# Two layers of attention and mixture-of-experts feed-forward over four sequences

A Trainium2 kernel in Tile, and a series of changes to it. Each change is traced through the code, then its result is given.

The kernel runs two attention and feed-forward layers over four batches of 512 tokens, with weights and activations in SBUF pools and matmul results in PSUM tags. In the second attention layer, `prepare1` returns a dictionary of numbered steps for a batch, each a part `pe`, which issues matmuls except in `sizes`, and a `rest`, which drains PSUM on ScalarE or VectorE where `pe` filled it and may go on to GpSimd. Its `project` step splits an fp32 projection into three bf16 parts, sends them by DMA to DRAM tiles of pool `a1d`, and `operands1` loads them back for the score matmuls. Pool `a1q` gives each tag one slot unless the `tile` call names another count. Instructions passed through `pin`, as in `mm1`, `act1` and `vec1`, keep program order; everything else is ordered by tracked reads and writes of tiles and by the release of slots.

## The inputs

The reference program's inputs, by name, type and shape:

~~~text
L0_attn_x: float32 [4, 512, 128]
L0_attn_Wq: float32 [128, 1024]
L0_attn_Wk: float32 [128, 1024]
L0_attn_Wv: float32 [128, 1024]
L0_attn_Wo: float32 [1024, 128]
L0_attn_betas: float32 [1, 16, 1, 64]
L0_attn_memory0: float32 [1, 16, 64, 64]
L0_attn_z0: float32 [1, 16, 1, 64]
L0_ffn_Wr: float32 [128, 8]
L0_ffn_Wg: float32 [8, 128, 64]
L0_ffn_Wu: float32 [8, 128, 64]
L0_ffn_Wd: float32 [8, 64, 128]
L0_ffn_Sg: float32 [128, 128]
L0_ffn_Su: float32 [128, 128]
L0_ffn_Sd: float32 [128, 128]
L0_ffn_expert_bias: float32 [8]
L1_attn_Wq: float32 [128, 128]
L1_attn_bq: float32 [128]
L1_attn_Wk: float32 [128, 128]
L1_attn_bk: float32 [128]
L1_attn_Wv: float32 [128, 128]
L1_attn_bv: float32 [128]
L1_attn_Wo: float32 [128, 128]
L1_attn_bo: float32 [128]
L1_attn_phase_modulators: float32 [16, 16]
L1_attn_interference_weights: float32 [16]
L1_ffn_wg1: float32 [128, 32]
L1_ffn_bg1: float32 [32]
L1_ffn_wg2: float32 [32, 8]
L1_ffn_w_in: float32 [8, 128, 256]
L1_ffn_w_out: float32 [8, 256, 128]
~~~

## The kernel

This version passes the check below. Parts that the changes do not touch are left out, as marked.

~~~python
import math
from contextlib import ExitStack
import numpy as np
import concourse.bass as bass
import concourse.tile as tile
from concourse import bass_isa, mybir
from concourse.masks import make_identity
from concourse._compat import with_exitstack
F32 = mybir.dt.float32
I32 = mybir.dt.int32
BF16 = mybir.dt.bfloat16
U32 = mybir.dt.uint32
AF = mybir.ActivationFunctionType
ALU = mybir.AluOpType
AX = mybir.AxisListType
PSUM = bass.MemoryType.PSUM
P = 128
B, S, D = 4, 512, 128
NT = 16
EPS = 1e-5
H0, DK, LSEG = 16, 64, 64
NEG = -1e30
SUM_MIN, SUM_MAX = 1e-25, 1e30
CUT = 600.0
# ... lines 25 to 27 left out
WC = 8
KERR = 2.7e-18 * 1000000.0
SCALE1 = 1.0 / math.sqrt(D1)
COS_IS_ONE = 2.0**-13
A = 0.325
LIMIT = 0.65
NF = 3
POLY = 6
STRIP = 50
ROWS1 = 65
MEET = (((0, 0), (0, 1), (1, 0), (1, 1)), ((0, 2), (2, 0), (1, 2), (2, 1)))
MAGIC = 1.5 * 2.0**23
TWO_PI = 6.283185
def channel_weights():
    s = LIMIT * np.cos((np.arange(161) + 0.5) * np.pi / 161)
    a = (1 - np.cos((np.arange(81) + 0.5) * np.pi / 81)) / 2
    parts = [np.exp(f * A * s) for f in (1, 2, 3)] + [s * s, s, np.ones_like(s)]
    c = np.linalg.lstsq(np.stack(parts, 1), np.exp(np.outer(s, a)), rcond=1e-15)[0]
    return np.polynomial.chebyshev.chebfit(2 * a - 1, c.T, POLY).T
def bc(ap, axis, n):
    shape = list(ap.shape)
    return ap.unsqueeze(axis).to_broadcast(shape[:axis] + [n] + shape[axis:])
class Kernel:
    def __init__(self, ctx, tc, ins, out):
        self.ctx, self.tc, self.nc, self.i, self.out = ctx, tc, tc.nc, ins, out
    def tiles_of(self, x, n):
        b, g, p = n // 4, (n // 2) % 2, n % 2
        return x[b].rearrange("(g q p t) d -> g p q t d", g=2, q=32, p=2, t=4)[g, p]
    def load_first(self, pool, pool_attn):
# ... lines 57 to 60 left out
        self.wr = pool.tile([P, NE], F32, name="wr")
        nc.gpsimd.dma_start(out=self.wr, in_=i["L0_ffn_Wr"])
        self.ebias = pool.tile([P, NE], F32, name="ebias")
        nc.gpsimd.dma_start(out=self.ebias, in_=i["L0_ffn_expert_bias"].partition_broadcast(P))
        self.sg = pool.tile([P, 128], F32, name="sg")
        nc.gpsimd.dma_start(out=self.sg, in_=i["L0_ffn_Sg"])
        self.su = pool.tile([P, 128], F32, name="su")
        nc.gpsimd.dma_start(out=self.su, in_=i["L0_ffn_Su"])
        self.sd = pool.tile([P, D], F32, name="sd")
        nc.gpsimd.dma_start(out=self.sd, in_=i["L0_ffn_Sd"])
        self.wg = pool.tile([P, NE, F0], F32, name="wg")
        nc.sync.dma_start(out=self.wg, in_=i["L0_ffn_Wg"].rearrange("e d f -> d e f"))
        self.wu = pool.tile([P, NE, F0], F32, name="wu")
        nc.sync.dma_start(out=self.wu, in_=i["L0_ffn_Wu"].rearrange("e d f -> d e f"))
        self.wd = pool.tile([P, NE // 2, D], F32, name="wd")
# ... lines 76 to 79 left out
        for w in ("Wq", "Wk", "Wv"):
            t = pool_attn.tile([P, H0 * DK], F32, name=f"l0{w}")
            nc.sync.dma_start(out=t, in_=i[f"L0_attn_{w}"])
            self.wqkv.append(t)
        self.wo = pool_attn.tile([P, H0, D], F32, name="l0wo")
# ... lines 85 to 90 left out
        self.gate = pool_attn.tile([P, 4, 2, DK], F32, name="gate")
# ... lines 92 to 97 left out
    def load_memory(self, pool):
# ... lines 99 to 102 left out
        for k in range(3):
            t = pool.tile([P, 4, 2, 2, DK + 1], F32, name=f"mz{k}")
# ... lines 105 to 111 left out
        self.cap = pool.tile([P, 2, LSEG], F32, name="cap")
# ... lines 113 to 120 left out
    def load_memory_any(self, pool):
        nc, i = self.nc, self.i
        self.mz0 = pool.tile([P, 4, 2, DK + 1], F32, name="mz0")
# ... lines 124 to 130 left out
        self.mask = pool.tile([P, LSEG], F32, name="mask")
# ... lines 132 to 138 left out
    def load_second_any(self, pool, keep):
        nc, i = self.nc, self.i
        for w in ("q", "k"):
            t = pool.tile([P, 4, 4, 32], F32, name=f"l1w{w}")
# ... lines 143 to 146 left out
            bt = pool.tile([P, 4], F32, name=f"l1b{w}")
# ... lines 148 to 152 left out
        self.wv = pool.tile([P, D], F32, name="l1wv")
        nc.sync.dma_start(out=self.wv, in_=i["L1_attn_Wv"])
        self.bv = pool.tile([P, D], F32, name="l1bv")
        nc.gpsimd.dma_start(out=self.bv, in_=i["L1_attn_bv"].partition_broadcast(P))
        self.w1["o"] = keep.tile([P, D], F32, name="l1wo")
        nc.sync.dma_start(out=self.w1["o"], in_=i["L1_attn_Wo"])
    def load_second(self, pool):
        nc, i = self.nc, self.i
        self.w1, self.b1, self.wt, self.bt = {}, {}, {}, {}
        for w in ("q", "k", "v"):
            self.w1[w] = pool.tile([P, D], F32, name=f"l1w{w}")
            nc.sync.dma_start(out=self.w1[w], in_=i[f"L1_attn_W{w}"])
            flat = pool.tile([P, D], F32, name=f"l1b{w}f")
            nc.gpsimd.dma_start(out=flat, in_=i[f"L1_attn_b{w}"].partition_broadcast(P))
            self.wt[w] = pool.tile([P, D], F32, name=f"l1w{w}t")
            self.bt[w] = pool.tile([P, D], F32, name=f"l1b{w}t")
# ... lines 169 to 173 left out
            if w != "v":
                self.b1[w] = pool.tile([P, 1], F32, name=f"l1b{w}")
                nc.gpsimd.dma_start(out=self.b1[w], in_=i[f"L1_attn_b{w}"].unsqueeze(1))
        self.b1["o"] = pool.tile([P, D], F32, name="l1bo")
        nc.gpsimd.dma_start(out=self.b1["o"], in_=i["L1_attn_bo"].partition_broadcast(P))
        self.pm = pool.tile([P, WL, H1], F32, name="pm")
# ... lines 180 to 182 left out
        self.iw = pool.tile([P, WL], F32, name="iw")
# ... lines 184 to 186 left out
        self.pm_hw = pool.tile([P, 2], F32, name="pm_hw")
        self.iw_hw = pool.tile([P, 1], F32, name="iw_hw")
        phases = i["L1_attn_phase_modulators"].rearrange("w (q m o) -> o q w m", o=2, q=4)
        self.wo_rep = pool.tile([P, 4, D], F32, name="wo_rep")
# ... lines 191 to 202 left out
    def load_experts(self, pool):
        nc, i = self.nc, self.i
        self.wg1 = pool.tile([P, G1], F32, name="wg1")
        nc.gpsimd.dma_start(out=self.wg1, in_=i["L1_ffn_wg1"])
        self.bg1 = pool.tile([G1, 1], F32, name="bg1")
        nc.gpsimd.dma_start(out=self.bg1, in_=i["L1_ffn_bg1"].unsqueeze(1))
        self.wg2 = pool.tile([G1, NE], F32, name="wg2")
        nc.gpsimd.dma_start(out=self.wg2, in_=i["L1_ffn_wg2"])
        self.w_in = pool.tile([P, NE, HF], F32, name="w_in")
        nc.sync.dma_start(out=self.w_in, in_=i["L1_ffn_w_in"].rearrange("e d h -> d e h"))
        self.w_out = pool.tile([P, NE, 2, D], F32, name="w_out")
# ... lines 214 to 217 left out
    def layernorm(self, pool, psum, layer):
        nc = self.nc
        mv = pool.tile([P, NT, 2], F32, name=f"mv{layer}")
        for n in range(NT):
            st = pool.tile([P, 6], F32, name=f"st{layer}_{n}", tag="st", bufs=3)
            nc.vector.bn_stats(st, self.x[:, n, :])
            nc.vector.bn_aggr(mv[:, n, :], st)
        rstd = pool.tile([P, NT], F32, name=f"rstd{layer}")
        nc.scalar.activation(rstd, mv[:, :, 1], AF.Sqrt, bias=self.eps)
        nc.vector.reciprocal(rstd, rstd)
        xnT = self.top.tile([P, NT, P], F32, name=f"xnT{layer}", tag="xnT")
        for b in range(B):
            pt = psum.tile([P, 4, P], F32, name=f"lnt{layer}_{b}", tag="t", bufs=2)
            for k in range(4):
                n = b * 4 + k
                xn = pool.tile([P, D], F32, name=f"xn{layer}_{n}", tag="xn", bufs=4)
# ... lines 234 to 240 left out
    def top_two(self, pool, vals, layer):
        nc = self.nc
        top = pool.tile([P, NT, 8], F32, name=f"top{layer}")
        idx = pool.tile([P, NT, 8], U32, name=f"idx{layer}")
# ... lines 245 to 247 left out
        idf = pool.tile([P, NT, 2], F32, name=f"idf{layer}")
        nc.vector.tensor_copy(idf, idx[:, :, 0:2])
        at = []
        for k in range(2):
            m = pool.tile([P, NT, NE], F32, name=f"at{layer}_{k}")
# ... lines 253 to 257 left out
    def pin(self, ins):
        return self.tc.keep_in_program_order(ins)
    def mm1(self, *args, **kw):
        return self.pin(self.nc.tensor.matmul(*args, **kw))
    def act1(self, *args, **kw):
        return self.pin(self.nc.scalar.activation(*args, **kw))
    def vec1(self, ins):
        return self.pin(ins)
    def ffn0(self, xnT):
        nc, tc = self.nc, self.tc
        g0 = self.top.tile([P, NT, D], F32, name="g0", tag="g")
        with tc.tile_pool(name="f0", bufs=1) as pool, tc.tile_pool(
            name="f0p", bufs=1, space=PSUM
        ) as psum:
            lp = psum.tile([P, NT, NE], F32, name="lp0", tag="sh")
# ... lines 273 to 276 left out
            lg = pool.tile([P, NT, NE], F32, name="lg0")
            nc.vector.tensor_tensor(lg, lp, bc(self.ebias, 1, NT), ALU.add)
            top, at = self.top_two(pool, lg, 0)
            ex = pool.tile([P, NT], F32, name="ex")
            nc.vector.tensor_tensor(ex, top[:, :, 1], top[:, :, 0], ALU.subtract)
            nc.scalar.activation(ex, ex, AF.Exp)
            p1 = pool.tile([P, NT], F32, name="p1")
            nc.vector.tensor_scalar_add(p1, ex, 1.0)
            nc.vector.reciprocal(p1, p1)
            p2 = pool.tile([P, NT], F32, name="p2")
            nc.vector.tensor_mul(p2, ex, p1)
            rw = pool.tile([P, NT, NE], F32, name="rw")
# ... lines 289 to 291 left out
            for b in range(B):
                toks = xnT[:, b * 4 : b * 4 + 4, :]
                def glu(w_gate, w_up, name):
                    pg = psum.tile([P, 4, P], F32, name=f"pg{name}", tag="pg", bufs=2)
                    pu = psum.tile([P, 4, P], F32, name=f"pu{name}", tag="pu", bufs=2)
                    nc.tensor.matmul(pg, lhsT=w_gate, rhs=toks, start=True, stop=True)
                    nc.tensor.matmul(pu, lhsT=w_up, rhs=toks, start=True, stop=True)
                    h = pool.tile([P, 4, P], F32, name=f"h{name}", tag="h", bufs=3)
                    nc.scalar.activation(h, pg, AF.Silu)
                    nc.vector.tensor_mul(h, h, pu)
                    return h
                acc = pool.tile([P, 4, D], F32, name=f"acc0_{b}", tag="acc", bufs=2)
                h = glu(self.sg, self.su, f"s{b}")
                sh = psum.tile([P, 4, D], F32, name=f"sh{b}", tag="sh")
# ... lines 306 to 310 left out
                for j in range(NE // 2):
# ... lines 312 to 316 left out
                    for r in range(2):
                        e, half = 2 * j + r, slice(r * 64, r * 64 + 64)
                        eo = psum.tile([P, 4, D], F32, name=f"eo{b}_{e}", tag=f"eo{r}")
# ... lines 320 to 332 left out
    def attn0(self, xnT, g0):
        nc, tc = self.nc, self.tc
        halves = [slice(0, 64), slice(64, 128)]
        self.sums0 = self.late.tile([P, 2, 2, 4], F32, name="sums0")
        nc.vector.memset(self.sums0, 1.0)
        with tc.tile_pool(name="a0", bufs=2) as pool, tc.tile_pool(
            name="a0p", bufs=1, space=PSUM
        ) as psum:
            nc.scalar.activation(self.gate, self.gate, AF.Sigmoid)
            gate2 = pool.tile([P, 4, 2, DK], F32, name="gate2", bufs=1)
            nc.vector.tensor_scalar(gate2, self.gate, -1.0, 1.0, ALU.mult, ALU.add)
            vone = []
            for k in range(3):
                t = pool.tile([P, 4, 2, DK + 1], F32, name=f"vone{k}", bufs=1)
# ... lines 347 to 349 left out
            def wide(name):
                return psum.tile([P, 2, S], F32, name=name, tag="w", bufs=3)
            def narrow(name):
                return psum.tile([P, S], F32, name=name, tag="t", bufs=2)
            def project(h):
                if h >= 2 * B:
                    return []
                qkv[h] = dst = [
                    pool.tile([P, 32, 64], F32, name=f"pj{h}_{wi}", tag=f"pj{wi}")
                    for wi in range(3)
                ]
                def chunk(wi, cq):
                    ps = narrow(f"pp{h}_{wi}_{cq}").rearrange("p (c k) -> p c k", c=4)
                    for c4 in range(4):
                        c = cq * 4 + c4
                        for p in range(2):
                            self.mm1(
                                ps[halves[p], c4, :],
                                lhsT=self.wqkv[wi][:, c * 64 : c * 64 + 64],
                                rhs=xnT[:, h * 2 + p, :], start=True, stop=True,
                            )
                    view = dst[wi].rearrange("d k (t c) -> d (k t) c", c=16)
                    self.act1(
                        view[:, :, cq * 4 : cq * 4 + 4], ps.rearrange("d c k -> d k c"), AF.Copy
                    )
                return [
                    (lambda wi=wi, cq=cq: chunk(wi, cq)) for wi in (1, 0, 2) for cq in range(4)
                ]
            def blocks(n, w):
                s = n % 4
                return qkv[n // 4][w][:, s * 8 : s * 8 + 8, :]
            def scores(n):
# ... lines 382 to 391 left out
                e = pool.tile([P, 2, 4, P], F32, name=f"E{n}", tag="E")
# ... lines 393 to 399 left out
            def last(n):
                return n % 8 == 7
            def elu_exp(n, w):
                t = pool.tile([P, 8, 64], F32, name=f"elu{w}{n}", tag=f"elu{w}")
                self.vec1(nc.vector.tensor_scalar_min(t, blocks(n, w), 0.0))
                self.act1(t, t, AF.Exp)
                seg[n][w] = t
            def elu(n, w):
                t = seg[n][w]
                self.vec1(nc.vector.scalar_tensor_tensor(
                    t, blocks(n, w), 0.0, t, ALU.max, ALU.add
                ))
            def key_sums(n):
                z = pool.tile([P, 8], F32, name=f"zs{n}", tag="zs")
                self.vec1(nc.vector.tensor_reduce(z, seg[n][1], AX.X, ALU.add))
                seg[n]["z"] = z
            def turn(n, src, name):
                ps = narrow(f"{name}{n}").rearrange("p (hp c) -> p hp c", hp=4)
                for hp in range(4):
                    self.pin(nc.tensor.transpose(
                        ps[:, hp], src[:, 2 * hp : 2 * hp + 2, :].rearrange("d a j -> d (a j)"),
                        self.ident,
                    ))
                return ps.rearrange("p hp (x d) -> p hp x d", x=2)
            def keys(n):
                t = pool.tile([P, 4, 2, DK], F32, name=f"sk{n}", tag="sk")
                self.act1(t, turn(n, seg[n][1], "pk"), AF.Copy)
                seg[n]["sk"] = t
            def values(n):
                t = vone[n % 3]
                self.act1(t[:, :, :, 0:DK], turn(n, blocks(n, 2), "pv"), AF.Copy)
            def heads(ps):
                return ps[:, :, 0 : 4 * (DK + 1)].rearrange("p x (y v) -> p x y v", v=DK + 1)
            def over(t):
                return t.rearrange("p (x hp) y d -> p x (hp y) d", x=2)
            def divided(ps, t, r, sums):
                self.vec1(nc.vector.reciprocal(r, sums))
                self.vec1(nc.vector.tensor_tensor(
                    over(t), heads(ps)[:, :, :, 0:DK], bc(r, 3, DK), ALU.mult
                ))
            def memory(n):
# ... lines 441 to 450 left out
                t = seg[n]["t1"] = pool.tile([P, 4, 2, DK], F32, name=f"t1{n}", tag="t1")
                r = pool.tile([P, 2, 4], F32, name=f"rm{n}", tag="rm")
# ... lines 453 to 479 left out
            def attend(n):
# ... lines 481 to 489 left out
                sums = pool.tile([P, 2, 4], F32, name=f"rd{n}", tag="rd")
# ... lines 491 to 495 left out
                t = pool.tile([P, 4, 2, DK], F32, name=f"t2{n}", tag="t2")
# ... lines 497 to 500 left out
            def attended(n):
                if n % 4 == 0:
                    attT[n // 4] = pool.tile([P, 4, 4, P], F32, name=f"attT{n}", tag="attT")
                ps = narrow(f"pa{n}").rearrange("p (hp c) -> p hp c", hp=4)
                for hp in range(4):
                    self.pin(nc.tensor.transpose(
                        ps[:, hp, :], seg[n]["att"][:, hp].rearrange("i p v -> i (p v)"),
                        self.ident,
                    ))
                self.act1(attT[n // 4][:, n % 4], ps, AF.Copy)
            def output(h):
# ... lines 512 to 520 left out
                sg = pool.tile([P, 2, D], F32, name=f"sg{h}", tag="sg")
# ... lines 522 to 569 left out
    def ffn1(self, xnT, between=()):
        nc, tc = self.nc, self.tc
        between = list(between)
        g1 = self.top.tile([P, NT, D], F32, name="g1", tag="g")
        with tc.tile_pool(name="f1", bufs=1) as pool, tc.tile_pool(
            name="f1p", bufs=1, space=PSUM
        ) as psum:
            lp = psum.tile([P, NT, NE], F32, name="lp1", tag="lp")
            for b in range(B):
                pg = psum.tile([P, 4, P], F32, name=f"pgr{b}", tag="ph", bufs=3)
# ... lines 580 to 583 left out
                gT = pool.tile([G1, 4, P], F32, name=f"gT{b}", tag="gT", bufs=2)
# ... lines 585 to 590 left out
            pb = pool.tile([P, NT, NE], F32, name="pb")
            sm = pool.tile([P, NT], F32, name="sm")
# ... lines 593 to 599 left out
            gw = pool.tile([P, NT, NE], F32, name="gw")
# ... lines 601 to 603 left out
            acc = pool.tile([P, NT, D], F32, name="acc1")
            done = None
            for b in range(B):
                toks = xnT[:, b * 4 : b * 4 + 4, :]
                for e in range(NE):
# ... lines 609 to 611 left out
                    h = pool.tile([P, 2, 4, P], F32, name=f"h1_{b}_{e}", tag="h", bufs=3)
                    for c in range(2):
                        ph = psum.tile([P, 4, P], F32, name=f"ph{b}_{e}_{c}", tag="ph", bufs=3)
# ... lines 615 to 619 left out
                    eo = psum.tile([P, 4, D], F32, name=f"eo1_{b}_{e}", tag="eo", bufs=3)
# ... lines 621 to 642 left out
    def cos_turns(self, out, turns, tmp):
        nc = self.nc
        nc.vector.tensor_scalar(tmp, turns, 0.25, MAGIC, ALU.add, ALU.add)
        nc.vector.scalar_tensor_tensor(tmp, tmp, MAGIC, turns, ALU.subtract, ALU.subtract)
        nc.scalar.activation(out, tmp, AF.Sin, bias=self.half_pi[: out.shape[0]], scale=-TWO_PI)
    def scales1(self, pool, keep):
        nc = self.nc
        nc.vector.tensor_scalar_mul(self.pm, self.pm, 1.0 / (2.0 * math.pi))
        tmp = pool.tile([P, WL, H1], F32, name="pmt")
        self.cos_turns(self.pm, self.pm, tmp)
        self.scl = keep.tile([P, H1, WL], F32, name="scl")
        nc.vector.scalar_tensor_tensor(
            self.scl.rearrange("p h w -> p w h"), self.pm, SCALE1, self.pm, ALU.mult, ALU.mult
        )
        nc.vector.tensor_scalar_mul(self.iw, self.iw, 1.0 / WL)
    def chebyshev(self, pool, a2, name):
        nc = self.nc
        rows, n = a2.shape
        t = pool.tile([rows, POLY + 1, n], F32, name=f"t{name}")
        nc.vector.memset(t[:, 0], 1.0)
        nc.vector.tensor_scalar_add(t[:, 1], a2, -1.0)
        for k in range(2, POLY + 1):
            nc.vector.scalar_tensor_tensor(
                t[:, k], t[:, 1], 2.0, t[:, k - 1], ALU.mult, ALU.mult
            )
            nc.vector.tensor_sub(t[:, k], t[:, k], t[:, k - 2])
        return t
    def mixing1(self, pool, keep):
        nc = self.nc
        w = channel_weights()
        self.to_den = keep.tile([P, 2, 4, 4, WL], F32, name="to_den")
        self.to_mix = keep.tile([P, 2, 2, 4, 32], F32, name="to_mix")
        nc.gpsimd.memset(self.to_mix, 0.0)
        self.diag = keep.tile([P, 4, 4], F32, name="diag")
        r = pool.tile([P, 1], F32, name="r")
# ... lines 678 to 683 left out
        for each in (32, WL, D1):
            m = pool.tile([P, 4], F32, name=f"of{each}")
# ... lines 686 to 697 left out
        self.count = keep.tile([P, 4, 4], F32, name="count")
# ... lines 699 to 707 left out
        cw = pool.tile([P, 6, POLY + 1], F32, name="cw")
# ... lines 709 to 711 left out
        a2 = pool.tile([P, H1 * WL], F32, name="a2")
        nc.vector.tensor_scalar_mul(a2, self.scl.rearrange("p h w -> p (h w)"), 2.0 / SCALE1)
        t = self.chebyshev(pool, a2, "hw")
        for x in range(2):
            own = pool.tile([P, POLY + 1], F32, name=f"own{x}")
            for j in range(3):
                sel = pool.tile([P, 1], F32, name=f"sel{x}_{j}")
# ... lines 719 to 725 left out
            acc = pool.tile([P, H1 * WL], F32, name=f"acc_{x}")
            nc.vector.tensor_scalar_mul(acc, t[:, 0], own[:, 0:1])
            for k in range(1, POLY + 1):
                nc.vector.scalar_tensor_tensor(
                    acc, t[:, k], own[:, k : k + 1], acc, ALU.mult, ALU.add
                )
            nc.vector.tensor_tensor(
                self.to_den[:, x], acc.rearrange("p (q u w) -> p u q w", u=4, q=4),
                bc(bc(of[32], 1, 4), 3, WL), ALU.mult,
            )
        turns = pool.tile([P, 2], F32, name="turns")
        nc.vector.tensor_scalar_mul(turns, self.pm_hw, 1.0 / (2.0 * math.pi))
        tmp = pool.tile([P, 2], F32, name="turns_t")
        self.cos_turns(turns, turns, tmp)
        b2 = pool.tile([P, 2], F32, name="b2")
        nc.vector.scalar_tensor_tensor(b2, turns, 2.0, turns, ALU.mult, ALU.mult)
        t = self.chebyshev(pool, b2, "u")
        c = pool.tile([P, 6, 2], F32, name="c6")
        part = pool.tile([P, 6, 2], F32, name="c6p")
        for k in range(POLY + 1):
            nc.vector.tensor_tensor(
                part if k else c, bc(cw[:, :, k], 2, 2), bc(t[:, k], 1, 6), ALU.mult
            )
            if k:
                nc.vector.tensor_add(c, c, part)
        nc.vector.tensor_scalar(c, c, self.iw_hw, 1.0 / WL, ALU.mult, ALU.mult)
        for x in range(2):
            for j in range(3):
                ch = pool.tile([P, 2, 4], F32, name=f"ch{x}_{j}")
                nc.vector.tensor_tensor(
                    ch, bc(c[:, 3 * x + j], 2, 4), bc(of[WL], 1, 2), ALU.mult
                )
                nc.vector.tensor_copy(
                    self.to_mix[:, x, :, :, 9 * j : 9 * j + D1], bc(ch, 3, D1)
                )
    def begin1(self):
        nc, keep = self.nc, self.keep1
        self.bounds = keep.tile([P, 2 * B * H1 + 2], F32, name="bounds")
        self.feat = keep.tile([P, 16, ROWS1 + P], F32, name="feat")
        nc.gpsimd.memset(self.feat[:, :, ROWS1 - 1 : ROWS1], 1.0)
        self.sets1 = []
        for k in range(2):
            strip = keep.tile([P, 4, H1, STRIP], F32, name=f"strip{k}")
            nc.gpsimd.memset(strip, 0.0)
            nc.gpsimd.memset(strip[:, :, :, 26:27], 1.0)
            lin = keep.tile([P, 2, 4, 4, 32], F32, name=f"lin{k}")
            nc.gpsimd.memset(lin, 0.0)
            self.sets1.append((strip, lin))
        self.rows1 = keep.tile([P, 4, S], F32, name="rows1")
        nc.gpsimd.memset(self.rows1[64:65], 1.0)
        self.rows2 = keep.tile([P, 4, S], F32, name="rows2")
        self.now1, self.banks1, self.inv1, self.prod1 = {}, {}, {}, {}
    def prepare1(self, b, xnT):
        nc, pool, psum = self.nc, self.a1q, self.a1qp
        toks = xnT[:, b * 4 : b * 4 + 4, :]
        strip, lin = self.sets1[b % 2]
        norms = self.bounds[:, 0 : 2 * B * H1].rearrange("p (a b h) -> p a b h", a=2, b=B)
        now = self.now1[b] = {"strip": strip, "lin": lin}
        def tokens(w):
            def pe():
                ps = psum.tile([P, 4, D], F32, name=f"pt{w}{b}", tag="prep")
                for k in range(4):
                    self.mm1(
                        ps[:, k, :], lhsT=xnT[:, b * 4 + k, :], rhs=self.wt[w],
                        start=True, stop=True,
                    )
                return ps
            def rest(ps):
                if w == "v":
                    self.vec1(nc.vector.tensor_tensor(
                        strip[:, :, :, 18:26], ps.rearrange("p k (h d) -> p k h d", d=D1),
                        bc(self.bt[w].rearrange("p (h d) -> p h d", d=D1), 1, 4), ALU.add,
                    ))
                    return
                twice = pool.tile([P, 4 * H1, 2 * D1], F32, name=f"tok{w}{b}", tag="tok")
                t = twice[:, :, 0:D1]
                self.vec1(nc.vector.tensor_tensor(
                    t.rearrange("p (k h) d -> p k h d", k=4),
                    ps.rearrange("p k (h d) -> p k h d", d=D1),
                    bc(self.bt[w].rearrange("p (h d) -> p h d", d=D1), 1, 4), ALU.add,
                ))
                sq = pool.tile([P, 4 * H1, D1], F32, name=f"tsq{w}{b}", tag="tsq")
                nc.gpsimd.tensor_mul(sq, t, t)
                now["squares" + w] = sq
                if w == "q":
                    return
                fours = "p (g r) d -> p g r d"
                nc.gpsimd.tensor_copy(
                    self.feat[:, :, 0:32].rearrange("p g (r d) -> p g r d", r=4),
                    t.rearrange(fours, r=4),
                )
                nc.gpsimd.tensor_copy(
                    self.feat[:, :, 32:64], sq.rearrange("p (g r) d -> p g (r d)", r=4)
                )
                nc.gpsimd.tensor_copy(twice[:, :, D1 : 2 * D1], t)
                for d in range(1, 5):
                    at = ROWS1 + 32 * (d - 1)
                    nc.gpsimd.tensor_mul(
                        self.feat[:, :, at : at + 32].rearrange("p g (r d) -> p g r d", r=4),
                        t.rearrange("p (g r) d -> p g r d", r=4),
                        twice[:, :, d : d + D1].rearrange("p (g r) d -> p g r d", r=4),
                    )
            return pe, rest
        def sizes(w):
            def rest(_):
                size = pool.tile([P, 4, H1], F32, name=f"size{w}{b}", tag="size")
                self.vec1(nc.vector.tensor_reduce(
                    size.rearrange("p k h -> p (k h)"), now["squares" + w], AX.X, ALU.add
                ))
                self.vec1(nc.vector.tensor_reduce(
                    norms[:, int(w == "k"), b], size.rearrange("p k h -> p h k"), AX.X, ALU.max
                ))
            return (lambda: None), rest
        def project(w):
            def pe():
                ps = psum.tile([P, S], F32, name=f"pj{w}{b}", tag="prep")
                self.mm1(ps, lhsT=self.w1[w], rhs=toks, start=True, stop=True)
                return ps
            def rest(ps):
                t = pool.tile([P, S], F32, name=f"{w}T{b}", tag="qT")
                self.act1(t, ps, AF.Identity, bias=self.b1[w])
                if w == "q":
                    dram = now["dram"] = self.a1d.tile(
                        [H1, 2 * D1, S], F32, name=f"qd{b}", tag="qd"
                    )
                    for k in range(2):
                        nc.sync.dma_start(out=dram[:, k * D1 : (k + 1) * D1, :], in_=t)
                dram = now["parts" + w] = self.a1d.tile(
                    [H1, 2, 4, D1, S], BF16, name=f"{w}d{b}", tag=f"{w}d"
                )
                for k in range(3):
                    part = pool.tile([P, S], BF16, name=f"part{w}{b}_{k}", tag=f"part{k}")
                    nc.gpsimd.tensor_copy(part, t)
                    if k < 2:
                        left = pool.tile([P, S], F32, name=f"left{w}{b}_{k}", tag="left", bufs=2)
                        nc.gpsimd.tensor_sub(left, t, part)
                        t = left
                    for x in range(2):
                        for i, pair in enumerate(MEET[x]):
                            if pair[w == "k"] == k:
                                nc.sync.dma_start(out=dram[:, x, i], in_=part)
            return pe, rest
        def forms(m):
            def pe():
                ps = psum.tile([P, 2, 4, 9], F32, name=f"pl{b}_{m}", tag="prep")
                for x, (at, rows) in enumerate(((0, ROWS1), (ROWS1, P))):
                    for k in range(4):
                        self.mm1(
                            ps[:rows, x], lhsT=self.feat[:, k * 4 + m, at : at + rows],
                            rhs=strip[:, k, 4 * m : 4 * m + 4, 18:27],
                            start=(k == 0), stop=(k == 3),
                        )
                return ps
            def rest(ps):
                for slot in range(3):
                    self.vec1(nc.vector.tensor_tensor(
                        lin[:ROWS1, 0, m, :, 9 * slot : 9 * slot + 9], ps[:ROWS1, 0],
                        bc(self.count[:ROWS1, slot], 2, 9), ALU.mult,
                    ))
                self.vec1(nc.vector.tensor_tensor(
                    lin[:, 1, m, :, 0:9], ps[:, 1], bc(self.count[:, 3], 2, 9), ALU.mult
                ))
            return pe, rest
        return {
            0: tokens("k"), 2: tokens("v"), 3: project("k"), 4: project("q"), 5: forms(0),
            6: forms(1), 7: sizes("k"), 11: forms(2), 12: forms(3), 13: tokens("q"),
            15: sizes("q"),
        }
    def operands1(self, b, m):
        nc, now = self.nc, self.now1[b]
        for w in ("q", "k"):
            src = now["parts" + w].rearrange("(r m) x i d s -> m x r (i d) s", m=4)[m]
            for x in range(2):
                t = self.a1q.tile([P, S], BF16, name=f"{w}{x}_{b}_{m}", tag=f"{w}{x}", bufs=3)
                nc.sync.dma_start(out=t, in_=src[x])
                now[w, x, m] = t
    def features1(self, b, m):
        nc = self.nc
        src = self.now1[b]["dram"].rearrange("(r m) j s -> m r j s", m=4)[m]
        one, two = self.rows1[:, m], self.rows2[:, m]
        for k in range(2):
            nc.sync.dma_start(out=one[k * 32 : k * 32 + 32], in_=src[:, 0:D1])
        nc.gpsimd.tensor_mul(one[32:64], one[32:64], one[32:64])
        other = self.a1q.tile([P, S], F32, name=f"other{b}_{m}", tag="other", bufs=1)
        for d in range(1, 5):
            rows = slice(d * 32 - 32, d * 32)
            nc.sync.dma_start(out=two[rows], in_=src[:, d : d + D1])
            nc.sync.dma_start(out=other[rows], in_=src[:, 0:D1])
        nc.gpsimd.tensor_mul(two, two, other)
    def bank1(self, b, m):
        now, psum = self.now1[b], self.a1p
        def pe():
            ps = psum.tile([P, S], F32, name=f"b1_{b}_{m}", tag="mix", bufs=2)
            for x, (rows, t) in enumerate(((ROWS1, self.rows1), (P, self.rows2))):
                self.mm1(
                    ps, lhsT=now["lin"][:rows, x, m].rearrange("p r d -> p (r d)"),
                    rhs=t[:rows, m], start=(x == 0), stop=(x == 1),
                )
            return ps
        def rest(ps):
            t = self.a1.tile([P, S], F32, name=f"bank1_{b}_{m}", tag="bank1", bufs=3)
            self.act1(t, ps, AF.Copy)
            self.banks1[b, m, 1] = t
        return pe, rest
    def sums1(self, b, mm):
        psum = self.a1p
        def pe():
            ps = psum.tile([P, S], F32, name=f"den{b}_{mm}", tag="mix", bufs=2)
            for x in range(2):
                for o in range(2):
                    m = 2 * mm + o
                    self.mm1(
                        ps[o * 64 : o * 64 + 64],
                        lhsT=self.to_den[:, x, m].rearrange("p q w -> p (q w)"),
                        rhs=self.banks1[b, m, x], start=(x == 0), stop=(x == 1),
                    )
            return ps
        def rest(ps):
            t = self.a1.tile([P, S], F32, name=f"inv{b}_{mm}", tag="inv", bufs=1)
            self.vec1(self.nc.vector.reciprocal(t, ps))
            self.inv1[b, mm] = t
        return pe, rest
    def quotients1(self, b, mm, x):
        psum = self.a1p
        def pe():
            out = []
            for o in range(2):
                ps = psum.tile([P, S], F32, name=f"mix{b}_{mm}_{x}_{o}", tag="mix", bufs=2)
                rows = slice(o * 64, o * 64 + 64)
                self.mm1(
                    ps, lhsT=self.to_mix[rows, x, mm].rearrange("p q r -> p (q r)"),
                    rhs=self.inv1[b, mm][rows], start=True, stop=True,
                )
                out.append(ps)
            return out
        def rest(out):
            for o in range(2):
                m = 2 * mm + o
                t = self.a1.tile([P, S], F32, name=f"pr{b}_{m}_{x}", tag=f"pr{x}", bufs=4 - 2 * x)
                self.vec1(self.nc.vector.tensor_mul(t, self.banks1[b, m, x], out[o]))
                if x == 0:
                    self.prod1[b, m] = t
                else:
                    self.nc.gpsimd.tensor_add(self.prod1[b, m], self.prod1[b, m], t)
        return pe, rest
    def output1(self, b, g1):
        nc, psum = self.nc, self.a1p
        def pe():
            po = psum.tile([P, 4, D], F32, name=f"po1_{b}", tag="mix", bufs=2)
            for k in range(4):
                for m in range(4):
                    self.mm1(
                        po[:, k, :], lhsT=self.prod1[b, m][:, k * P : (k + 1) * P],
                        rhs=self.wo_rep[:, m], start=(m == 0), stop=(m == 3),
                    )
            return po
        def rest(po):
            y = self.a1.tile([P, 4, D], F32, name=f"y{b}", tag="pr1", bufs=2)
            self.vec1(nc.vector.tensor_tensor(y, po, bc(self.b1["o"], 1, 4), ALU.add))
            nc.gpsimd.tensor_mul(y, y, g1[:, b * 4 : b * 4 + 4, :])
            nc.gpsimd.tensor_add(y, y, self.x[:, b * 4 : b * 4 + 4, :])
            for k in range(4):
                nc.sync.dma_start(out=self.tiles_of(self.out, b * 4 + k), in_=y[:, k])
        return pe, rest
    def attn1(self, xnT, g1):
        nc, tc = self.nc, self.tc
        flag = self.late.tile([P, 1], I32, name="flag")
        with tc.tile_pool(name="a1", bufs=2) as self.a1, tc.tile_pool(
            name="a1p", bufs=1, space=PSUM
        ) as self.a1p:
            pool, psum = self.a1, self.a1p
            def scores(i):
                b, m, k = i // 16, i // 4 % 4, i % 4
                now = self.now1[b]
                out = [
                    psum.tile([P, 2, S], F32, name=f"s{i}_{pair}", tag="s", bufs=2)
# ... lines 1002 to 1012 left out
            def function(i, f, src):
                out = []
                for pair in range(2):
                    t = pool.tile([P, 2, S], F32, name=f"e{f}_{i}_{pair}", tag=f"e{f}", bufs=4)
                    if f == 0:
                        self.act1(t, src[pair], AF.Exp, scale=SCALE1 * A)
                    elif f == 1:
                        self.act1(t, src[pair], AF.Square)
                    else:
                        self.vec1(nc.vector.tensor_mul(t, src[0][pair], src[1][pair]))
                    out.append(t)
                return out
            def over_keys(i, f, ex):
                b, m, k = i // 16, i // 4 % 4, i % 4
                if k == 0 and f == 0:
                    self.acc = psum.tile([P, S], F32, name=f"acc{b}_{m}", tag="acc")
# ... lines 1029 to 1036 left out
            def bank0(i):
                t = pool.tile([P, S], F32, name=f"bank0_{i}", tag="bank0", bufs=3)
                self.vec1(nc.vector.tensor_copy(t, self.acc))
                self.banks1[(i - 4) // 16, (i - 4) // 4 % 4, 0] = t
            def mixing(b, t):
                if t in (1, 3, 5, 9) and b == 0:
                    return None
                return {
                    1: lambda: self.sums1(b - 1, 1), 3: lambda: self.quotients1(b - 1, 1, 0),
                    5: lambda: self.quotients1(b - 1, 1, 1), 9: lambda: self.output1(b - 1, g1),
                    7: lambda: self.bank1(b, 0), 8: lambda: self.bank1(b, 1),
                    10: lambda: self.sums1(b, 0), 12: lambda: self.quotients1(b, 0, 0),
                    13: lambda: self.bank1(b, 2), 14: lambda: self.quotients1(b, 0, 1),
                    15: lambda: self.bank1(b, 3),
                }.get(t, lambda: None)()
# ... lines 1052 to 1058 left out
            for i in range(n):
# ... lines 1060 to 1080 left out
                if nxt:
                    e0 = function(i + 1, 0, e0)
                for rest, ps in waiting:
                    rest(ps)
                if nxt:
# ... lines 1086 to 1088 left out
            bank0(n)
            for rest, ps in waiting:
                rest(ps)
            for pe, rest in (
# ... lines 1093 to 1101 left out
            every = keep.tile([P, nb + 2], F32, name="every")
            nc.gpsimd.partition_all_reduce(every, bounds, P, bass_isa.ReduceOp.max)
            big = keep.tile([P, B * H1], F32, name="big")
            nc.vector.tensor_mul(big, every[:, 0 : B * H1], every[:, B * H1 : nb])
            most = keep.tile([P, 1], F32, name="most")
            nc.vector.tensor_reduce(most, big, AX.X, ALU.max)
            bad = keep.tile([P, 3], F32, name="bad")
# ... lines 1109 to 1116 left out
    def attn0_any(self, xnT, g0):
        nc, tc = self.nc, self.tc
        with tc.tile_pool(name="a0c", bufs=2) as pool, tc.tile_pool(
            name="a0cp", bufs=2, space=PSUM
        ) as psum:
            nc.scalar.activation(self.gate, self.gate, AF.Sigmoid)
            vone = []
            for k in range(3):
                t = pool.tile([P, 4, 2, DK + 1], F32, name=f"vone{k}", bufs=1)
# ... lines 1126 to 1128 left out
            for b in range(B):
                mz = self.mz0
                for g in range(2):
                    qT, kT, vT, sqT = self.project0_any(pool, psum, xnT, b, g)
                    attT = pool.tile([P, 4, 4, P], F32, name=f"attT{b}_{g}", tag="attT")
# ... lines 1134 to 1140 left out
                    for p in range(2):
                        n, half = b * 4 + g * 2 + p, slice(p * 64, p * 64 + 64)
                        po = psum.tile([P, D], F32, name=f"po{n}", tag="proj")
# ... lines 1144 to 1148 left out
                        sg = pool.tile([P, D], F32, name=f"sg{n}", tag="sg")
                        nc.vector.tensor_mul(sg, po, g0[:, n, :])
                        nc.vector.tensor_add(self.x[:, n, :], self.x[:, n, :], sg)
    def project0_any(self, pool, psum, xnT, b, g):
        nc = self.nc
        outs = []
        for wi, w in enumerate(self.wqkv):
            dst = pool.tile([P, 32, 64], F32, name=f"pj{b}_{g}_{wi}", tag=f"pj{wi}")
            view = dst.rearrange("d k (t c) -> d (k t) c", c=16)
            for cq in range(4):
                ps = psum.tile([P, 4, P], F32, name=f"pp{b}_{g}_{wi}_{cq}", tag="proj")
# ... lines 1160 to 1174 left out
        sq = pool.tile([P, 32, 64], F32, name=f"sq{b}_{g}", tag="sq")
# ... lines 1176 to 1179 left out
    def segment0_any(self, pool, psum, name, s, qT, kT, vT, sqT, attT, mz, vone, last):
        nc = self.nc
        halves = [slice(0, 64), slice(64, 128)]
        sc = psum.tile([P, 8, 64], F32, name=f"sc{name}", tag="sd")
# ... lines 1184 to 1189 left out
        pr = pool.tile([P, 8, 64], F32, name=f"pr{name}", tag="pr")
# ... lines 1191 to 1193 left out
        nmx = pool.tile([P, 8], F32, name=f"nmx{name}", tag="nmx")
# ... lines 1195 to 1197 left out
        den = pool.tile([P, 8], F32, name=f"den{name}", tag="den")
# ... lines 1199 to 1201 left out
        pk = psum.tile([P, 4, 2, 64], F32, name=f"pk{name}", tag="t")
# ... lines 1203 to 1208 left out
        if not last:
            sk = pool.tile([P, 4, 2, 64], F32, name=f"sk{name}", tag="sk")
# ... lines 1211 to 1213 left out
        pv = psum.tile([P, 4, 2, 64], F32, name=f"pv{name}", tag="t")
# ... lines 1215 to 1221 left out
        t2 = pool.tile([P, 4, 2, DK], F32, name=f"t2{name}", tag="t2")
        for p in range(2):
            mm = psum.tile([P, 4, DK + 1], F32, name=f"mm{name}_{p}", tag=f"m{p}", bufs=1)
# ... lines 1225 to 1230 left out
            rm = pool.tile([P, 4], F32, name=f"rm{name}_{p}", tag="rm")
            nc.vector.reciprocal(rm, mm[:, :, DK])
            nc.vector.tensor_mul(t2[:, :, p, :], mm[:, :, 0:DK], bc(rm, 2, DK))
        if not last:
            new = pool.tile([P, 4, 2, DK + 1], F32, name=f"mz{name}", tag="mz")
            for a in range(2):
                mu = psum.tile([P, 4, DK + 1], F32, name=f"mu{name}_{a}", tag=f"m{a}", bufs=1)
# ... lines 1238 to 1246 left out
        pp = psum.tile([P, 4, 2, 64], F32, name=f"pt{name}", tag="t")
# ... lines 1248 to 1253 left out
        prT = pool.tile([P, 4, 2, 64], F32, name=f"prT{name}", tag="prT")
        nc.scalar.copy(prT, pp)
        dot = psum.tile([P, 4, 2, DK], F32, name=f"dot{name}", tag="sd")
# ... lines 1257 to 1263 left out
        att = pool.tile([P, 4, 2, DK], F32, name=f"att{name}", tag="att")
# ... lines 1265 to 1267 left out
        pa = psum.tile([P, 4, P], F32, name=f"pa{name}", tag="t")
# ... lines 1269 to 1274 left out
    def project1_any(self, xnT, keep):
        nc, tc = self.nc, self.tc
        self.qk = {}
        with tc.tile_pool(name="p1", bufs=1) as pool, tc.tile_pool(
            name="p1p", bufs=1, space=PSUM
        ) as psum:
            for w in ("q", "k"):
                t = keep.tile([P, 4, NT, P], F32, name=f"l1{w}T")
                for u in range(4):
                    for b in range(B):
                        ps = psum.tile([P, 4, P], F32, name=f"pq{w}_{u}_{b}", tag="pq", bufs=4)
# ... lines 1286 to 1294 left out
            self.v = keep.tile([P, NT, D], F32, name="l1v")
            for b in range(B):
                ps = psum.tile([P, 4, D], F32, name=f"pv1_{b}", tag="pv", bufs=2)
# ... lines 1298 to 1305 left out
    def attn1_any(self, g1):
        nc, tc = self.nc, self.tc
        tag = "c"
        with tc.tile_pool(name=f"a1{tag}", bufs=2) as pool, tc.tile_pool(
            name=f"a1p{tag}", bufs=2, space=PSUM
        ) as psum:
            for b in range(B):
                for qt in range(4):
                    n = b * 4 + qt
                    comb = pool.tile([P, D], F32, name=f"comb{tag}{n}", tag="comb")
                    for h in range(H1):
                        self.head1(pool, psum, f"{tag}{n}_{h}", n, b, h, comb)
                    pc = psum.tile([P, P], F32, name=f"pc{tag}{n}", tag="o")
                    nc.tensor.transpose(pc, comb, self.ident)
                    cT = pool.tile([P, P], F32, name=f"cT{tag}{n}", tag="cT")
                    nc.vector.tensor_copy(cT, pc)
                    po = psum.tile([P, D], F32, name=f"po1{tag}{n}", tag="o")
                    nc.tensor.matmul(po, lhsT=cT, rhs=self.w1["o"], start=True, stop=True)
                    y = pool.tile([P, D], F32, name=f"y{tag}{n}", tag="y")
# ... lines 1325 to 1328 left out
    def head1(self, pool, psum, name, n, b, h, comb):
        nc = self.nc
        u, rows = h // 4, slice((h % 4) * 32, (h % 4) * 32 + D1)
        ps = psum.tile([P, S], F32, name=f"s{name}", tag="s")
# ... lines 1333 to 1336 left out
        acc = pool.tile([P, S], F32, name=f"acc{name}", tag="acc")
        for w0 in range(0, WL, WC):
            part = f"{name}_{w0}"
            ex = pool.tile([P, WC, S], F32, name=f"ex{part}", tag="ex", bufs=3)
            den = pool.tile([P, WC], F32, name=f"den{part}", tag="den")
            scl = self.scl[:, h, w0 : w0 + WC]
            nc.vector.tensor_tensor(ex, bc(ps, 1, WC), bc(scl, 2, S), ALU.mult)
            tu = pool.tile([P, WC, S], F32, name=f"tu{part}", tag="tu", bufs=1)
            tm = pool.tile([P, WC, S], F32, name=f"tm{part}", tag="tm", bufs=1)
# ... lines 1346 to 1350 left out
            nmx = pool.tile([P, WC], F32, name=f"nmx{part}", tag="nmxc")
# ... lines 1352 to 1366 left out
        pt = psum.tile([P, 4, P], F32, name=f"pt{name}", tag="pt")
        for k in range(4):
            nc.tensor.transpose(pt[:, k, :], acc[:, k * P : (k + 1) * P], self.ident)
        aT = pool.tile([P, 4, P], F32, name=f"aT{name}", tag="aT")
        nc.scalar.copy(aT, pt)
        pav = psum.tile([P, D1], F32, name=f"pav{name}", tag="o")
# ... lines 1373 to 1379 left out
    def run(self):
        nc, tc, ctx = self.nc, self.tc, self.ctx
        self.top = ctx.enter_context(tc.tile_pool(name="top", bufs=1))
        self.eps = self.top.tile([P, 1], F32, name="eps")
        nc.vector.memset(self.eps, EPS)
        self.half_pi = self.top.tile([P, 1], F32, name="half_pi")
        nc.vector.memset(self.half_pi, math.pi / 2.0)
        self.ident = self.top.tile([P, P], F32, name="ident")
        make_identity(nc, self.ident)
        self.iota = self.top.tile([P, NE], F32, name="iota")
# ... lines 1390 to 1393 left out
        self.x = self.top.tile([P, NT, D], F32, name="x")
        late = self.late = ctx.enter_context(tc.tile_pool(name="late", bufs=1))
        with tc.tile_pool(name="wf1", bufs=1) as wf1:
            with tc.tile_pool(name="w0", bufs=1) as w0:
                with tc.tile_pool(name="wf0", bufs=1) as wf0:
# ... lines 1399 to 1402 left out
                    with tc.tile_pool(name="ln0", bufs=1) as pool, tc.tile_pool(
# ... lines 1404 to 1406 left out
                    with tc.tile_pool(name="mx", bufs=1) as mx:
# ... lines 1408 to 1411 left out
            with tc.tile_pool(name="ln1", bufs=1) as pool, tc.tile_pool(
# ... lines 1413 to 1416 left out
            keep, prep, prepp, dram = (
                tc.tile_pool(name="a1k", bufs=1, side="right"),
                tc.tile_pool(name="a1q", bufs=1, side="right"),
                tc.tile_pool(name="a1qp", bufs=1, space=PSUM, side="right"),
                tc.tile_pool(name="a1d", bufs=2, space=bass.MemoryType.DRAM),
# ... lines 1422 to 1436 left out
    def run_any(self):
        tc = self.tc
        with tc.tile_pool(name="wf1c", bufs=1) as wf1:
            self.load_experts(wf1)
            with tc.tile_pool(name="w0c", bufs=1) as w0:
                self.load_first(w0, w0)
                self.load_memory_any(w0)
                with tc.tile_pool(name="ln2", bufs=1) as pool, tc.tile_pool(
# ... lines 1445 to 1449 left out
            with tc.tile_pool(name="ln3", bufs=1) as pool, tc.tile_pool(
# ... lines 1451 to 1454 left out
        with tc.tile_pool(name="keep", bufs=1) as keep:
            with tc.tile_pool(name="l2c", bufs=1) as pool:
# ... lines 1457 to 1460 left out
def kernel_body(ctx: ExitStack, tc: tile.TileContext, ins: dict, out: bass.AP):
    Kernel(ctx, tc, ins, out).run()
_OUTS = [((4, 512, 128), "float32")]
def kernel(**inputs):
# ... lines 1465 to 1469 left out
    for name in inputs:
        a = _np.ascontiguousarray(inputs[name])
        arrays[f"in_{name}_dram"] = a
        args[name] = nc.dram_tensor(
# ... lines 1474 to 1476 left out
    out = nc.dram_tensor(
# ... lines 1478 to 1484 left out
~~~

## The check

Each version is built for the chip and then run in the instruction-level simulator with its race detector on. The run must end, and the outputs must be finite and agree with the reference within bounds. A version can fail by a data race (a PSUM bank conflict among them), a semaphore race, a deadlock, NaN or inf, wrong values, a read of memory that it has not written, or a refusal by the build. The simulator fills memory that was never written with NaN and refuses most reads of bytes that still belong to an earlier tile. Tile gives a tile its slot at its first write; tiles of one tag take their slots in the order in which the code first writes them, while other ready work may be reordered; a deadlock over slots is found when the kernel is built.

## Change 1, to the kernel above

~~~diff
--- before.py
+++ after.py
@@ -806,7 +806,13 @@
                 ))
                 sq = pool.tile([P, 4 * H1, D1], F32, name=f"tsq{w}{b}", tag="tsq")
                 nc.gpsimd.tensor_mul(sq, t, t)
-                now["squares" + w] = sq
+                size = pool.tile([P, 4, H1], F32, name=f"size{w}{b}", tag="size")
+                self.vec1(nc.vector.tensor_reduce(
+                    size.rearrange("p k h -> p (k h)"), sq, AX.X, ALU.add
+                ))
+                self.vec1(nc.vector.tensor_reduce(
+                    norms[:, int(w == "k"), b], size.rearrange("p k h -> p h k"), AX.X, ALU.max
+                ))
                 if w == "q":
                     return
                 fours = "p (g r) d -> p g r d"
@@ -826,16 +832,6 @@
                         twice[:, :, d : d + D1].rearrange("p (g r) d -> p g r d", r=4),
                     )
             return pe, rest
-        def sizes(w):
-            def rest(_):
-                size = pool.tile([P, 4, H1], F32, name=f"size{w}{b}", tag="size")
-                self.vec1(nc.vector.tensor_reduce(
-                    size.rearrange("p k h -> p (k h)"), now["squares" + w], AX.X, ALU.add
-                ))
-                self.vec1(nc.vector.tensor_reduce(
-                    norms[:, int(w == "k"), b], size.rearrange("p k h -> p h k"), AX.X, ALU.max
-                ))
-            return (lambda: None), rest
         def project(w):
             def pe():
                 ps = psum.tile([P, S], F32, name=f"pj{w}{b}", tag="prep")
@@ -857,7 +853,7 @@
                     part = pool.tile([P, S], BF16, name=f"part{w}{b}_{k}", tag=f"part{k}")
                     nc.gpsimd.tensor_copy(part, t)
                     if k < 2:
-                        left = pool.tile([P, S], F32, name=f"left{w}{b}_{k}", tag="left", bufs=2)
+                        left = pool.tile([P, S], F32, name=f"left{w}{b}_{k}", tag="left")
                         nc.gpsimd.tensor_sub(left, t, part)
                         t = left
                     for x in range(2):
@@ -888,8 +884,7 @@
             return pe, rest
         return {
             0: tokens("k"), 2: tokens("v"), 3: project("k"), 4: project("q"), 5: forms(0),
-            6: forms(1), 7: sizes("k"), 11: forms(2), 12: forms(3), 13: tokens("q"),
-            15: sizes("q"),
+            6: forms(1), 11: forms(2), 12: forms(3), 13: tokens("q"),
         }
     def operands1(self, b, m):
         nc, now = self.nc, self.now1[b]
~~~

The change moves the two `size` reductions from the separate `sizes` steps into the `rest` of `tokens`, and drops `bufs=2` from the `left` tile in `project`. Two things are to be checked: whether the pinned reductions read `sq` only after the GpSimd multiply has written it, and whether each `left` tile can get its slot while the subtraction writing it still reads `t`.

In `rest` of `tokens` a pinned VectorE add writes `t`, `nc.gpsimd.tensor_mul(sq, t, t)` writes `sq`, and the pinned `tensor_reduce` that reads `sq` is traced after both. Its read of `sq` is a tracked dependency across engines, so it waits for the multiply to complete. The first place holds.

`a1q` is opened with `bufs=1`, and `left` now names no count of its own, so its tag has one slot. At `k = 0`, `nc.gpsimd.tensor_sub(left, t, part)` puts the first remainder in that slot, and `t = left` makes it the source. At `k = 1` the same line reads this remainder and makes the first write of a second `left` tile.

That write needs the slot. The slot comes free when every reader of the first remainder has finished. One of those readers is this subtraction, which cannot start without the slot. Two tiles must be live on one slot already in the first `project("k")`, so the build finds a deadlock.

Verdict: it deadlocks.

Result: the version deadlocked.

~~~text
DeadlockException: Deadlock detected!
Tile leftk0_1_5371 (needed by I-5372, InstTensorTensor from kernel.py::857) is waiting for a slot of tag 'left' of pool 'a1q' (bufs=1); all of that tag's slots are held by leftk0_0_5364.
Tile k0_0_3_6457 (needed by I-6458, InstDMACopy from kernel.py::895) is waiting for a slot of tag 'k0' of pool 'a1q' (bufs=3); all of that tag's slots are held by k0_0_0_6068, k0_0_1_6076, k0_0_2_6246.
If the tiles on a line above must be live at the same time, raise bufs= for their tag or give some of them another tag.
  line 1475, in kernel: with tile.TileContext(nc) as tc:
~~~

## Change 2, to the kernel above

~~~diff
--- before.py
+++ after.py
@@ -797,27 +797,27 @@
                         bc(self.bt[w].rearrange("p (h d) -> p h d", d=D1), 1, 4), ALU.add,
                     ))
                     return
-                twice = pool.tile([P, 4 * H1, 2 * D1], F32, name=f"tok{w}{b}", tag="tok")
-                t = twice[:, :, 0:D1]
+                t = pool.tile([P, 4 * H1, D1], F32, name=f"tok{w}{b}", tag="tok")
                 self.vec1(nc.vector.tensor_tensor(
-                    t.rearrange("p (k h) d -> p k h d", k=4),
-                    ps.rearrange("p k (h d) -> p k h d", d=D1),
-                    bc(self.bt[w].rearrange("p (h d) -> p h d", d=D1), 1, 4), ALU.add,
+                    t.rearrange("p (k h) d -> p k (h d)", k=4), ps, bc(self.bt[w], 1, 4), ALU.add
                 ))
                 sq = pool.tile([P, 4 * H1, D1], F32, name=f"tsq{w}{b}", tag="tsq")
                 nc.gpsimd.tensor_mul(sq, t, t)
-                now["squares" + w] = sq
+                size = pool.tile([P, 4, H1], F32, name=f"size{w}{b}", tag="size")
+                self.vec1(nc.vector.tensor_reduce(
+                    size.rearrange("p k h -> p (k h)"), sq, AX.X, ALU.add
+                ))
+                self.vec1(nc.vector.tensor_reduce(
+                    norms[:, int(w == "k"), b], size.rearrange("p k h -> p h k"), AX.X, ALU.max
+                ))
                 if w == "q":
                     return
-                fours = "p (g r) d -> p g r d"
-                nc.gpsimd.tensor_copy(
-                    self.feat[:, :, 0:32].rearrange("p g (r d) -> p g r d", r=4),
-                    t.rearrange(fours, r=4),
-                )
-                nc.gpsimd.tensor_copy(
-                    self.feat[:, :, 32:64], sq.rearrange("p (g r) d -> p g (r d)", r=4)
-                )
-                nc.gpsimd.tensor_copy(twice[:, :, D1 : 2 * D1], t)
+                fours = "p (g r) d -> p g (r d)"
+                nc.gpsimd.tensor_copy(self.feat[:, :, 0:32], t.rearrange(fours, r=4))
+                nc.gpsimd.tensor_copy(self.feat[:, :, 32:64], sq.rearrange(fours, r=4))
+                twice = pool.tile([P, 4 * H1, 2 * D1], F32, name=f"twice{b}", tag="twice")
+                for k in range(2):
+                    nc.gpsimd.tensor_copy(twice[:, :, k * D1 : (k + 1) * D1], t)
                 for d in range(1, 5):
                     at = ROWS1 + 32 * (d - 1)
                     nc.gpsimd.tensor_mul(
@@ -826,16 +826,6 @@
                         twice[:, :, d : d + D1].rearrange("p (g r) d -> p g r d", r=4),
                     )
             return pe, rest
-        def sizes(w):
-            def rest(_):
-                size = pool.tile([P, 4, H1], F32, name=f"size{w}{b}", tag="size")
-                self.vec1(nc.vector.tensor_reduce(
-                    size.rearrange("p k h -> p (k h)"), now["squares" + w], AX.X, ALU.add
-                ))
-                self.vec1(nc.vector.tensor_reduce(
-                    norms[:, int(w == "k"), b], size.rearrange("p k h -> p h k"), AX.X, ALU.max
-                ))
-            return (lambda: None), rest
         def project(w):
             def pe():
                 ps = psum.tile([P, S], F32, name=f"pj{w}{b}", tag="prep")
@@ -855,11 +845,9 @@
                 )
                 for k in range(3):
                     part = pool.tile([P, S], BF16, name=f"part{w}{b}_{k}", tag=f"part{k}")
-                    nc.gpsimd.tensor_copy(part, t)
+                    self.vec1(nc.vector.tensor_copy(part, t))
                     if k < 2:
-                        left = pool.tile([P, S], F32, name=f"left{w}{b}_{k}", tag="left", bufs=2)
-                        nc.gpsimd.tensor_sub(left, t, part)
-                        t = left
+                        nc.gpsimd.tensor_sub(t, t, part)
                     for x in range(2):
                         for i, pair in enumerate(MEET[x]):
                             if pair[w == "k"] == k:
@@ -888,8 +876,7 @@
             return pe, rest
         return {
             0: tokens("k"), 2: tokens("v"), 3: project("k"), 4: project("q"), 5: forms(0),
-            6: forms(1), 7: sizes("k"), 11: forms(2), 12: forms(3), 13: tokens("q"),
-            15: sizes("q"),
+            6: forms(1), 11: forms(2), 12: forms(3), 13: tokens("q"),
         }
     def operands1(self, b, m):
         nc, now = self.nc, self.now1[b]
~~~

The change folds `sizes` into `tokens`, splits `twice` from a narrower `tok` tile, and in `project` copies to `part` on VectorE and subtracts into `t` in place. Two things are to be checked: whether every `twice` element read by the shifted products is written first, and whether each in-place subtraction on `t` follows all reads of its old value, the `qd` DMAs included.

The slice `strip[:, :, :, 18:26]` receives rows of `d=D1`, so `D1` is 8 and `twice` has 16 columns. The loop `for k in range(2)` copies `t` into columns 0 to 7 and 8 to 15. The products read `d : d + D1` for `d` from 1 to 4, which is columns 1 to 11. Every column read has been written, and the tracked dependency puts both copies first. The narrower `t` is filled whole, since the add's output view covers 4 by 128 values.

In `project`, `act1` writes `t`, for "q" two sync DMAs read it into `qd`, and the `part` copy reads it. `nc.gpsimd.tensor_sub(t, t, part)` is traced after these. It overwrites bytes they read, so it waits for the copy and for both DMAs to complete. Input and output are the same elements and no new slot is needed. The next copy reads `t` after the subtraction, and `k = 2` subtracts nothing. The `size` reductions stand before `if w == "q": return`, so both halves of `norms` are written. A pinned copy that needs a `part` slot waits for the DMAs and the subtraction of the previous call, which need earlier copies, not a later copy.

Verdict: it passes the check.

Result: the version passed the check.

## Change 3, to the kernel above

This one passes the check and is taken as given; later changes start from it.

~~~diff
--- before.py
+++ after.py
@@ -806,7 +806,13 @@
                 ))
                 sq = pool.tile([P, 4 * H1, D1], F32, name=f"tsq{w}{b}", tag="tsq")
                 nc.gpsimd.tensor_mul(sq, t, t)
-                now["squares" + w] = sq
+                size = pool.tile([P, 4, H1], F32, name=f"size{w}{b}", tag="size")
+                self.vec1(nc.vector.tensor_reduce(
+                    size.rearrange("p k h -> p (k h)"), sq, AX.X, ALU.add
+                ))
+                self.vec1(nc.vector.tensor_reduce(
+                    norms[:, int(w == "k"), b], size.rearrange("p k h -> p h k"), AX.X, ALU.max
+                ))
                 if w == "q":
                     return
                 fours = "p (g r) d -> p g r d"
@@ -826,16 +832,6 @@
                         twice[:, :, d : d + D1].rearrange("p (g r) d -> p g r d", r=4),
                     )
             return pe, rest
-        def sizes(w):
-            def rest(_):
-                size = pool.tile([P, 4, H1], F32, name=f"size{w}{b}", tag="size")
-                self.vec1(nc.vector.tensor_reduce(
-                    size.rearrange("p k h -> p (k h)"), now["squares" + w], AX.X, ALU.add
-                ))
-                self.vec1(nc.vector.tensor_reduce(
-                    norms[:, int(w == "k"), b], size.rearrange("p k h -> p h k"), AX.X, ALU.max
-                ))
-            return (lambda: None), rest
         def project(w):
             def pe():
                 ps = psum.tile([P, S], F32, name=f"pj{w}{b}", tag="prep")
@@ -855,11 +851,9 @@
                 )
                 for k in range(3):
                     part = pool.tile([P, S], BF16, name=f"part{w}{b}_{k}", tag=f"part{k}")
-                    nc.gpsimd.tensor_copy(part, t)
+                    self.vec1(nc.vector.tensor_copy(part, t))
                     if k < 2:
-                        left = pool.tile([P, S], F32, name=f"left{w}{b}_{k}", tag="left", bufs=2)
-                        nc.gpsimd.tensor_sub(left, t, part)
-                        t = left
+                        nc.gpsimd.tensor_sub(t, t, part)
                     for x in range(2):
                         for i, pair in enumerate(MEET[x]):
                             if pair[w == "k"] == k:
@@ -888,8 +882,7 @@
             return pe, rest
         return {
             0: tokens("k"), 2: tokens("v"), 3: project("k"), 4: project("q"), 5: forms(0),
-            6: forms(1), 7: sizes("k"), 11: forms(2), 12: forms(3), 13: tokens("q"),
-            15: sizes("q"),
+            6: forms(1), 11: forms(2), 12: forms(3), 13: tokens("q"),
         }
     def operands1(self, b, m):
         nc, now = self.nc, self.now1[b]
~~~

## Change 4, on top of change 3

~~~diff
--- before.py
+++ after.py
@@ -851,9 +851,11 @@
                 )
                 for k in range(3):
                     part = pool.tile([P, S], BF16, name=f"part{w}{b}_{k}", tag=f"part{k}")
-                    self.vec1(nc.vector.tensor_copy(part, t))
+                    nc.gpsimd.tensor_copy(part, t)
                     if k < 2:
-                        nc.gpsimd.tensor_sub(t, t, part)
+                        left = pool.tile([P, S], F32, name=f"left{w}{b}_{k}", tag="left", bufs=2)
+                        nc.gpsimd.tensor_sub(left, t, part)
+                        t = left
                     for x in range(2):
                         for i, pair in enumerate(MEET[x]):
                             if pair[w == "k"] == k:
~~~

The change moves the `part` copy in `project` back to GpSimd and writes each remainder to a `left` tile with `bufs=2` instead of into `t`. Two things are to be checked: whether two `left` slots cover every remainder live at once, across the "k" and "q" calls too, and whether the pinned `size` reductions in `tokens` see a finished `sq`.

One call of `project` makes two `left` tiles, at `k = 0` and `k = 1`, and the tag has `bufs=2`. The subtraction at `k = 1` reads the first remainder and writes the second, so two tiles are live on two slots. In the following "q" call, the first `left` takes the slot of the "k" call's first remainder, whose readers are the `part1` copy and the second subtraction. The second takes the slot of the other remainder, whose one reader is the `part2` copy. All these readers are traced earlier, and none reads a remainder of the "q" call. Both waits can end.

In `tokens`, `nc.gpsimd.tensor_mul(sq, t, t)` is traced before the pinned `tensor_reduce` with input `sq`. The read is a tracked dependency, so VectorE waits for the completion of the multiply. The multiply needs `t`, written by the pinned add before it, and the single `tsq` slot, held by an older `sq` until its own reduction and, for "k", the copy into `feat` have read it. No pinned later instruction stands in that chain.

Verdict: it passes the check.

Result: the version passed the check.
